# A change to a kernel

A Trainium2 kernel in raw Bass. Each change is traced through the code before it is run; then its result is given, and at the end why.

## The inputs

From the reference program:

~~~python
kernel_name = 'mk_macaron_d2_jaxref_r8_0cad33'
~~~

The reference program's inputs, by name, type and shape:

~~~text
L0_attn_x: float32 [4, 256, 512]
L0_attn_wq: float32 [512, 512]
L0_attn_wk: float32 [512, 128]
L0_attn_wv: float32 [512, 128]
L0_attn_wo: float32 [512, 512]
L0_ffn_gate_w: float32 [8, 512]
L0_ffn_base_w: float32 [512, 512]
L0_ffn_base_b: float32 [512]
L0_ffn_lora_A: float32 [8, 16, 512]
L0_ffn_lora_B: float32 [8, 512, 16]
L1_attn_in_proj_w: float32 [18560, 512]
L1_attn_conv_w: float32 [10240, 1, 4]
L1_attn_conv_b: float32 [10240]
L1_attn_dt_bias: float32 [128]
L1_attn_D: float32 [128]
L1_attn_norm_w: float32 [8192]
L1_attn_out_proj_w: float32 [512, 8192]
L1_ffn_W_gate: float32 [1376, 512]
L1_ffn_W_up: float32 [1376, 512]
L1_ffn_W_down: float32 [512, 1376]
~~~

## The kernel

This version passes the check below. Parts that the changes do not touch are left out, as marked.

~~~python
from contextlib import ExitStack
import numpy as np
import concourse.bass as bass
from concourse import mybir
ALU = mybir.AluOpType
ACT = mybir.ActivationFunctionType
F32 = mybir.dt.float32
F32R = mybir.dt.float32r
BF16 = mybir.dt.bfloat16
AX = mybir.AxisListType
P = 128
B, S, D = 4, 256, 512
KC = D // P
NT = B * S // P
# ... lines 15 to 18 left out
NH, NKV, HD = 32, 8, 16
NQKV = (NH + 2 * NKV) * HD
F = 1376
NF = -(-F // P)
MH, MP, NG, NST = 128, 64, 8, 128
# ... lines 24 to 26 left out
SLOTA, SLOTB = 6, 4
# ... lines 28 to 35 left out
def build(nc, x_in, w0_in, b0_in, lb_in, wqkv_in, wo_in, fa_in, fb_in, ma_in, mb_in, dtw_in, chp_in, cst_in, out):
    ctx = ExitStack()
    top = [-(-nc.sbuf_base // 64) * 64]
    def place(name, shape, dt, at=None):
        size = int(np.prod(shape[1:])) * (2 if dt == BF16 else 4)
        where = top[0] if at is None else at
        t = nc.alloc_sbuf_tensor_at(name, shape, dt, offset=where)
        if at is None:
            top[0] += -(-size // 32) * 32
# ... lines 45 to 56 stand in the diff
    slotA_at = top[0]
    wAh = place("wAh", [P, SLOTA, 512], F32R)
    wAl = place("wAl", [P, SLOTA, 512], F32R)
    slotB_at = top[0]
    wBh = place("wBh", [P, SLOTB, 512], F32R)
    wBl = place("wBl", [P, SLOTB, 512], F32R)
    rawA = place("rawA", [P, SLOTA, 512], F32, slotA_at + SLOTA * 512 * 4)
    rawB = place("rawB", [P, SLOTB, 512], F32, slotB_at + SLOTB * 512 * 4)
    region = top[0]
    wqh = place("wqh", [P, KC, NQKV], F32R, slotA_at)
    wql = place("wql", [P, KC, NQKV], F32R, slotA_at + KC * NQKV * 4)
    woh = place("woh", [P, KC, D], F32R, slotB_at)
    wol = place("wol", [P, KC, D], F32R, slotB_at + KC * D * 4)
    oT_at = top[0]
    worh = place("wo_raw", [P, KC, D], F32)
# ... lines 72 to 74 left out
    w0h = place("w0h", [P, KC, W0], F32R)
    w0l = place("w0l", [P, KC, W0], F32R)
# ... lines 77 to 88 left out
    vv = place("vv", [P, NT, NKV, 3 * HD], F32)
# ... lines 90 to 92 left out
    w0raw = place("w0raw", [P, KC, W0], F32, kT_at)
# ... lines 94 to 112 left out
    def head_bank(k, t):
        if k == 2 and t < 2:
            return 3 + t
        if k == 3 and t in (2, 3):
            return (4, 7)[t - 2]
        return 1
# ... lines 119 to 128 left out
    wqraw = place("wqraw", [P, KC, NQKV], F32, wq_at)
# ... lines 130 to 175 left out
    ps = ctx.enter_context(nc.psum_tensor("ps", [P, 8, 512], F32))
# ... lines 177 to 181 left out
    def sem(name):
        return ctx.enter_context(nc.semaphore(name))
    x_in_s = [sem(f"x_loaded{t}") for t in range(NT)]
    cst_in_s = sem("constants_loaded")
    chp_s = sem("params_loaded")
    w0_s = [sem(f"w0_loaded{kc}") for kc in range(KC)]
    lb_s, wq_s, wo_s, b0_s = (sem(n) for n in ("lb_loaded", "wqkv_loaded", "wo_loaded", "b0_loaded"))
    wres_hi, wres_lo = sem("resident_hi"), sem("resident_lo")
    w0_hi, w0_lo = sem("w0_hi"), sem("w0_lo")
    const_b = sem("bf16_constants")
    pads = sem("pads_cleared")
    x_new = sem("x_tile_updated")
    ln_var, ln_rstd, ln_norm, ln_tp, ln_hi, ln_lo = (
        sem(n) for n in ("ln_variance", "ln_rstd", "ln_normalized", "ln_transposed", "ln_hi", "ln_lo"))
    dve_step = sem("dve_step")
    act_step = sem("act_step")
    l0_bias, l0_mm, l0_max, l0_exp, l0_lw = (sem(n) for n in ("l0_bias", "l0_products", "l0_max", "l0_exp", "l0_lw"))
    l0_lwt, l0_lwhi, l0_lwlo, l0_lora = (sem(n) for n in ("l0_lw_transposed", "l0_lw_hi", "l0_lw_lo", "l0_lora"))
    a_proj, a_v, a_rope, a_qkt, a_qt, a_kt = (
        sem(n) for n in ("a_projected", "a_v_ready", "a_rope_ready", "a_qk_transposed", "a_qT_ready", "a_kT_ready"))
    a_qh, a_ql, a_kh, a_kl, a_pt2, a_tr2 = (
        sem(n) for n in ("a_q_hi", "a_q_lo", "a_k_hi", "a_k_lo", "a_probsT_second_ready", "a_second_transposed"))
    a_s, a_nm, a_exp, a_rc, a_p, a_tr, a_pt, a_pv, a_ohi, a_olo, a_o = (
        sem(n) for n in ("a_scores", "a_negmax", "a_exp", "a_recip", "a_probs", "a_probs_transposed", "a_probsT_ready",
                         "a_pv", "a_out_hi", "a_out_lo", "a_out_projected"))
    rawA_s = [sem(f"rawA_loaded{i}") for i in range(SLOTA)]
    rawB_s = [sem(f"rawB_loaded{i}") for i in range(SLOTB)]
    A_hi, A_lo, B_hi, B_lo = (sem(n) for n in ("wA_hi", "wA_lo", "wB_hi", "wB_lo"))
    f_gu, f_g, f_h, f_hh, f_hl = (
        sem(n) for n in ("f_gate_up", "f_silu", "f_hidden", "f_hidden_hi", "f_hidden_lo"))
    m_dtp, m_dts, m_dtd, m_dtt, m_dA, m_cst, m_csf, m_end, m_u, m_wdt, m_erow, m_ctt, m_ctok, m_scr = (
        sem(n) for n in ("m_dt_product", "m_dt_act", "m_dt_ready", "m_dt_transposed", "m_dA", "m_cumsum", "m_cs_ready",
                         "m_to_chunk_end", "m_chunk_end_decay", "m_end_weights", "m_start_decay", "m_cs_transposed",
                         "m_cs_tokens", "m_scratch_written"))
    m_dttok = sem("m_dt_tokens")
    m_in, m_acc, m_tap, m_conv, m_gate = (
        sem(n) for n in ("m_in_product", "m_conv_start", "m_conv_taps", "m_conv_silu", "m_gate_silu"))
    m_cb, m_cbm, m_exp, m_s, m_tr, m_xdt = (
        sem(n) for n in ("m_cb_product", "m_cb_masked", "m_exp", "m_s", "m_x_transposed", "m_xdt"))
    m_rows = [sem(f"m_rows_loaded{i}") for i in range(2)]
    m_y, m_yx, m_yg, m_yhi, m_ylo, m_sq, m_ss, m_out, m_osum = (
        sem(n) for n in ("m_y", "m_y_skip", "m_y_gated", "m_y_hi", "m_y_lo", "m_sq", "m_sumsq", "m_out_product",
                         "m_out_summed"))
# ... lines 225 to 230 stand in the diff
    m_rstd = sem("m_rstd")
    m_var = sem("m_mean_square")
    ln_shift = sem("ln_shift")
    m_par = sem("m_params")
    out_s = sem("out_stored")
    XB = [0, 0, 8, 16, 24, 24 + NT * NG]
    A0M = 2 * 2 * NF
# ... lines 238 to 240 left out
    B0G = 2 * NF
# ... lines 242 to 244 left out
    OB = 2 * NF
    DN = [0, OB + NT * NG * TPG // 2]
# ... lines 247 to 254 left out
    def ln_tile(k, t):
        return (k, t) if t < NT else (k + 1, t - NT)
    def ln_steps(i, k):
        steps = {1 + j: (k, AHEAD + j) for j in range(NT - AHEAD)}
        if i == 0:
            steps.update({NF + 2 + j: (k + 1, j) for j in range(AHEAD)})
# ... lines 261 to 296 left out
    def after_slot_fill(n, ring):
        return 16 * (n // ring + 1)
    @block.sync
    def _(sp):
# ... lines 301 to 309 stand in the diff
        sp.dma_start(chp[:, :], chp_in).then_inc(chp_s, 16)
        sp.dma_start(wqraw[:, :, :], wqkv_in).then_inc(wq_s, 16)
        sp.dma_start(worh[:, :, :], wo_in).then_inc(wo_s, 16)
        def load_A(n, src, g=0, per=0):
            slot, m = n % SLOTA, n - SLOTA
            if g == 0 and A0G <= m < A0G + 4:
                sp.wait_ge(m_in, chunk_count(0, 2 * (m - A0G) + 1))
            elif A0G <= m and n < A0F + SLOTA:
                sp.wait_ge(m_in, g * (2 * per) + 2 * (m - A0G) + 2)
            elif m == A0M:
                sp.wait_ge(m_dtp, 2)
            elif m >= 0:
                sp.wait_ge(f_gu, m + 1 if m < A0M else 4 * NF + m - A0F + 1)
            sp.dma_start(rawA[:, slot, :], src).then_inc(rawA_s[slot], 16)
        def load_B(n, src, g=0, per=0):
            slot, m = n % SLOTB, n - SLOTB
            if m >= B0F:
                sp.wait_ge(m_out, DN[1] + m - B0F + 1)
            elif m >= B0G or per:
                sp.wait_ge(m_out, g * (NT * per // 2) + OB + NT * ((m - B0G) // 2 + 1))
            elif m >= 0:
                sp.wait_ge(m_out, m + 1)
            sp.dma_start(rawB[:, slot, :], src).then_inc(rawB_s[slot], 16)
        def swiglu_loads(a0, b0, first):
            if first:
                sp.wait_ge(a_o, NT)
            else:
                for u in range(4):
                    load_A(a0 + u, fa_in[u // 2, u % 2])
            for h in range(2):
                for f in range(NF):
                    for u in range(2):
                        n = (h * NF + f) * 2 + u
                        if first or n >= 4:
                            load_A(a0 + n, fa_in[f, u])
                    load_B(b0 + h * NF + f, fb_in[f])
# ... lines 346 to 351 left out
        def mamba_rows(v, g):
            k = g * TPG + v
            if not (isinstance(k, int) and k < 2):
                sp.wait_ge(m_y, 2 * (k - 1) + FREE)
            h = slice(2 * k, 2 * k + 2) if isinstance(k, int) else bass.ds(2 * k, 2)
            sp.dma_start(eb[:, v % 2, :, :, :], scr[h].partition_broadcast(P)).then_inc(m_rows[v % 2], 16)
        def step(v, g, last=False):
# ... lines 359 to 370 left out
        def first_rows(p):
            rows, last = slice(4 * p, 4 * p + 4), slice(4 * p + 1, 4 * p + 4, 2)
            sp.wait_ge(m_csf, p + 1)
            sp.dma_start(scr[:, rows, :], csf[:, rows, :]).then_inc(m_scr, 16)
            sp.wait_ge(m_scr, 16 * (p + 1))
            sp.dma_start(eb[:, 0, :, rows, :], scr[0:2, rows, :].partition_broadcast(P)).then_inc(m_first[p], 16)
            for h in range(2):
                sp.dma_start(eb[:, 0, h, NT + 2 * p:NT + 2 * p + 2, :],
# ... lines 379 to 384 left out
        sp.dma_start(eb[:, 1, :, 0:NT, :], scr[2:4, 0:NT, :].partition_broadcast(P)).then_inc(m_rows[1], 16)
        for h in range(2):
            sp.dma_start(eb[:, 1, h, NT:NT + B, :],
# ... lines 388 to 390 left out
        sp.wait_ge(m_erow, 1)
        sp.dma_start(scr[:, NT:NT + B, :], erow[:, :, :]).then_inc(m_scr, 16)
        sp.wait_ge(m_scr, 48)
# ... lines 394 to 401 left out
        for t in range(NT):
            sp.wait_ge(x_new, XB[5] + NT + t + 1)
            sp.dma_start(ot[:, t, :], x[:, t, :]).then_inc(out_s, 16)
        sp.wait_ge(out_s, 16 * NT)
    @block.gpsimd
    def _(pool):
        nc.gpsimd.memset(vv[:, :, :, :], 0.0).then_inc(pads, 1)
        def layer_rstd(k, t):
            pool.wait_ge(ln_var, 8 * k + t + 1)
            s = t % 2
            nc.gpsimd.tensor_tensor(brs[:, s:s + 1], brs[:, s:s + 1], cst[:, C_POW:C_POW + 1],
                                    ALU.pow).then_inc(ln_rstd, 1)
# ... lines 414 to 417 left out
        for t in range(3):
            layer_rstd(0, t)
        pool.wait_ge(w0_lo, KC)
        split_lo(0, lbl[:, :], lb_raw[:, :], lbh[:, :])
        pool.wait_ge(b0_s, 16)
        nc.gpsimd.tensor_scalar(bh[:, :], bh[:, :], 0.5, None, ALU.mult).then_inc(const_b, 1)
        pool.wait_ge(const_b, 1)
        def bias(i, k):
            for t in range(NT + AHEAD - 3):
                layer_rstd(*ln_tile(k, t + 3))
                if t < NT:
                    pool.wait_ge(ln_norm, 8 * k + t + 1)
                    pool.wait_ge(l0_lw, 8 * i + t + 1)
                    nc.gpsimd.tensor_tensor(x[:, t, :], x[:, t, :], bh[:, :], ALU.add).then_inc(l0_bias, 1)
                if i == 0 and 3 <= t < 7:
                    split_lo(1, wql[:, t - 3, :], wqraw[:, t - 3, :], wqh[:, t - 3, :])
                if i == 0 and 1 <= t < 3:
                    for tt in range(2):
                        nc.gpsimd.memset(kBD[0][:, t - 1, tt, :, :].bitcast(F32), 0.0).then_inc(pads, 1)
# ... lines 437 to 441 left out
        def key_lo(b, j):
            rows = slice(32 * j, 32 * j + 32)
# ... lines 444 to 449 left out
            else:
                pool.wait_ge(pads, PADS)
            nc.gpsimd.tensor_tensor(kk[rows, 1, :, j, :], kT[rows, :, b * S:(b + 1) * S],
                                    kk[rows, 0, :, j, :].bitcast(F32), ALU.subtract).then_inc(a_kl, 1)
        for t in range(NT):
            if t == NT - 1:
                pool.wait_ge(a_proj, NT)
                nc.gpsimd.memset(kBD[1][:, :, :, :, :].bitcast(F32), 0.0).then_inc(pads, 1)
            if AHEAD + 2 <= t + 3 < NT:
                layer_rstd(1, t + 3)
# ... lines 460 to 462 left out
            if t < 2:
                layer_rstd(1, AHEAD + t)
# ... lines 465 to 485 left out
        def lo_A(n, g=0, per=0):
            pool.wait_ge(A_hi, g * per + n + 1)
            slot = n % SLOTA
            nc.gpsimd.tensor_tensor(wAl[:, slot, :], rawA[:, slot, :], wAh[:, slot, :].bitcast(F32),
                                    ALU.subtract).then_inc(A_lo, 1)
# ... lines 491 to 495 left out
        for t in range(3):
            layer_rstd(2, t)
        bias(1, 2)
        def swiglu(i, k, a0, b0):
            steps = ln_steps(i, k)
            layer_rstd(k, AHEAD)
            layer_rstd(k, AHEAD + 1)
            for s in range(2 * NF):
                if s + 2 < 2 * NF or i == 0:
                    lo_A(a0 + 2 * (s + 2))
                    lo_A(a0 + 2 * (s + 2) + 1)
                if s + 1 < 2 * NF:
                    lo_B(b0 + s + 1)
                if s == NF and i == 0:
                    layer_rstd(k + 1, 0)
                    layer_rstd(k + 1, 1)
                if s in steps:
                    kn, t = steps[s]
                    if t % 4 < 2:
                        layer_rstd(kn, t + 2)
# ... lines 516 to 518 left out
        for t in range(AHEAD, NT):
            layer_rstd(4, t)
        lo_B(B0G)
        lo_B(B0G + 1)
        def square(v, g, p):
            pool.wait_ge(m_yg, 2 * (g * TPG + v) + p + 1 + FREE)
            half = slice(512 * p, 512 * p + 512)
# ... lines 526 to 539 left out
        def step(v, g, last=False, first=False):
# ... lines 541 to 552 left out
        def last_rstd(p):
            pool.wait_ge(m_var, NG + p + FREE)
            tiles = slice(4 * p, 4 * p + 4)
            nc.gpsimd.tensor_tensor(rstd[:, tiles], ss[:, tiles], cst[:, C_POW:C_POW + 4],
                                    ALU.pow).then_inc(m_rstd, 1)
        def finish():
            last_rstd(0)
            for t in range(AHEAD):
                layer_rstd(5, t)
# ... lines 562 to 579 left out
    def _(act):
        def layer_hi(k, t, bank):
            act.wait_ge(ln_tp, 8 * k + t + 1)
            nc.scalar.activation(xTh[:, :, t * P:(t + 1) * P], ps[:, bank, :].rearrange("p (k t) -> p k t", k=KC),
# ... lines 584 to 591 left out
        def w0_split(kc):
            act.wait_ge(w0_s[kc], 16)
            nc.scalar.activation(w0h[:, kc, :], w0raw[:, kc, :], ACT.Copy).then_inc(w0_hi, 1)
# ... lines 595 to 607 left out
        def hi_A(n, g=0, per=0):
            act.wait_ge(rawA_s[n % SLOTA], g * (16 * per // SLOTA) + after_slot_fill(n, SLOTA))
            nc.scalar.activation(wAh[:, n % SLOTA, :], rawA[:, n % SLOTA, :], ACT.Copy).then_inc(A_hi, 1)
# ... lines 611 to 613 left out
        def values(t):
            act.wait_ge(a_proj, t + 1)
            act.wait_ge(pads, 1)
            nc.scalar.activation(vv[:, t, :, HD:2 * HD],
# ... lines 618 to 625 left out
        def experts(i, k):
            def head_hi(t):
                layer_hi(*ln_tile(k, t), head_bank(*ln_tile(k, t)))
            def weighted_hi(m):
                n = 8 * i + m
                act.wait_ge(l0_lwt, n + 1)
                if n >= 2:
                    act.wait_ge(l0_lora, n - 1)
                nc.scalar.activation(lwTh[:, n % 2, :], ps[:, 0, 0:P], ACT.Copy).then_inc(l0_lwhi, 1)
            def gate_exp(t):
                act.wait_ge(l0_max, 8 * i + t + 1)
                nc.scalar.activation(e2[:, t % 2, :], v8[:, t % 2, 0:1], ACT.Exp, bias=v8[:, t % 2, 1:2],
                                     scale=-1.0).then_inc(l0_exp, 1)
            for t in range(NT):
                head_hi(t + 1)
                normalise(*ln_tile(k, t + 2))
# ... lines 642 to 647 stand in the diff
                    attention_constants()
                if i == 0 and t == 2:
                    act.wait_ge(wq_s, 16)
                    nc.scalar.activation(wqh[:, :, :], wqraw[:, :, :], ACT.Copy).then_inc(wres_hi, 1)
                if i == 0 and t == 4:
                    act.wait_ge(wo_s, 16)
                    nc.scalar.activation(woh[:, :, :], worh[:, :, :], ACT.Copy).then_inc(wres_hi, 1)
                if i == 1 and 1 <= t <= 4:
# ... lines 656 to 673 stand in the diff
            act.wait_ge(a_kt, 2 * b + 2)
            act.wait_ge(pads, PADS + min(b, 1))
            if b >= 2:
                act.wait_ge(a_s, UNITS * (b - 1))
            nc.scalar.activation(kBD[b % 2][rows, 0, :, j, :], kT[rows, :, b * S:(b + 1) * S],
                                 ACT.Copy).then_inc(a_kh, 1)
        def queries(t):
            act.wait_ge(a_qkt, t + 1)
            for m in range(2):
                nc.scalar.activation((xTh, xTl)[m][:, :, t * P:(t + 1) * P],
# ... lines 684 to 708 left out
        for n in range(N + LAG + 2):
# ... lines 710 to 720 left out
            elif n == N + 4:
                layer_hi(2, 0, head_bank(2, 0))
# ... lines 723 to 747 left out
        def swiglu(i, k, a0, b0):
            steps = ln_steps(i, k)
            for s in range(2 * NF):
                n = 2 * NF * i + s
                if s + 2 < 2 * NF or i == 0:
                    hi_A(a0 + 2 * (s + 2))
                    hi_A(a0 + 2 * (s + 2) + 1)
                if s + 1 < 2 * NF:
                    hi_B(b0 + s + 1)
                act.wait_ge(f_gu, 2 * n + 1)
# ... lines 758 to 763 left out
                if s >= 2:
                    act.wait_ge(m_out, DN[i] + s - 1)
# ... lines 766 to 777 left out
        def fetch_starts(to, g, n):
            heads = slice(2 * TPG * g, 2 * TPG * g + n) if isinstance(g, int) else bass.ds(g * (2 * TPG), n)
# ... lines 780 to 793 left out
        def conv_silu(g, c):
            tile, half = c // 2, slice(512 * (c % 2), 512 * (c % 2) + 512)
# ... lines 796 to 830 left out
        def y_hi(g, v, p):
            k = g * TPG + v
            act.wait_ge(m_yg, 2 * k + p + 1 + FREE)
            act.wait_ge(m_out, g * (NT * TPG // 2) + OB + NT * (v // 2) - 4 + 4 * p)
# ... lines 835 to 837 left out
        def step(v, g, last=False, first=False):
# ... lines 839 to 914 left out
        def dt_act(p, i):
            cols = slice(512 * p, 512 * p + 512)
            if i == 0:
                act.wait_ge(m_dtp, p + 1)
                nc.scalar.activation(dts[:, 0, cols], ps[:, (3, 6)[p], :], ACT.Identity,
# ... lines 920 to 922 left out
            if i == 1:
                nc.scalar.activation(dts[:, 1, cols], dts[:, 0, cols], ACT.Abs).then_inc(m_dts, 1)
            elif i == 2:
                nc.scalar.activation(dts[:, 2, cols], dts[:, 1, cols], ACT.Exp, scale=-1.0).then_inc(m_dts, 1)
            else:
                nc.scalar.activation(dts[:, 1, cols], dts[:, 2, cols], ACT.Ln, bias=1.0).then_inc(m_dts, 1)
# ... lines 929 to 1018 left out
    def _(dve):
# ... lines 1020 to 1024 left out
        def layer_stats(k, t):
            s = t % 2
            if k == 0:
                dve.wait_ge(x_in_s[t], 16)
            else:
                dve.wait_ge(x_new, XB[k] + t + 1)
            link(nc.vector.bn_stats(bst[:, s, :], x[:, t, :]))
            link(nc.vector.bn_aggr(bmv[:, s, :], bst[:, s, :]))
# ... lines 1033 to 1040 left out
        def shift(k, t):
            a, n = t % 2, 8 * k + t
            dve.wait_ge(ln_rstd, n + 1)
            if n >= 2:
                dve.wait_ge(ln_norm, n - 1)
            nc.vector.tensor_scalar(bsh[:, a:a + 1], bmv[:, a, 0:1], brs[:, a:a + 1], -1.0, ALU.mult,
                                    ALU.mult).then_inc(ln_shift, 1)
        def layer_lo(k, t, bank):
            dve.wait_ge(ln_hi, 8 * k + t + 1)
            cols = slice(t * P, (t + 1) * P)
            nc.vector.tensor_tensor(xTl[:, :, cols], ps[:, bank, :].rearrange("p (k t) -> p k t", k=KC),
                                    xTh[:, :, cols].bitcast(F32), ALU.subtract).then_inc(ln_lo, 1)
# ... lines 1053 to 1062 left out
        def statistics(k, t):
            if 8 * k + t >= 2:
                dve.wait_ge(ln_norm, 8 * k + t - 1)
            layer_stats(k, t)
        def add_attention(t):
            dve.wait_ge(a_o, t + 1)
            nc.vector.tensor_tensor(x[:, t, :], ps[:, 0, :], x[:, t, :], ALU.add).then_inc(x_new, 1)
        def experts(i, k):
            def w0_rest(kc):
                dve.wait_ge(w0_hi, kc + 1)
                nc.vector.tensor_tensor(w0l[:, kc, :], w0raw[:, kc, :], w0h[:, kc, :].bitcast(F32),
                                        ALU.subtract).then_inc(w0_lo, 1)
            if i == 0:
# ... lines 1076 to 1087 stand in the diff
                dve.wait_ge(l0_bias, 8 * i + m + 1)
                nc.vector.scalar_tensor_tensor(out=x[:, m, 0:HALF0], in0=ps[:, 2 + m % 3, 0:HALF0], scalar=0.5,
                                               in1=x[:, m, 0:HALF0], op0=ALU.mult, op1=ALU.add)
                nc.vector.scalar_tensor_tensor(out=x[:, m, HALF0:D], in0=ps[:, 5 + m % 3, 0:D - HALF0], scalar=0.5,
                                               in1=x[:, m, HALF0:D], op0=ALU.mult,
                                               op1=ALU.add).then_inc(x_new, 1)
            def weighted_lo(m):
                n = 8 * i + m
                dve.wait_ge(l0_lwhi, n + 1)
                nc.vector.tensor_tensor(lwTl[:, n % 2, :], ps[:, 0, 0:P], lwTh[:, n % 2, :].bitcast(F32),
                                        ALU.subtract).then_inc(l0_lwlo, 1)
            def head_lo(t):
                layer_lo(*ln_tile(k, t), head_bank(*ln_tile(k, t)))
            def gates(t):
                s, bank = t % 2, 5 + t % 3
                logits = ps[:, bank, W0 - E - HALF0:W0 - HALF0]
                dve.wait_ge(l0_mm, 8 * i + t + 1)
                nc.vector.max(v8[:, s, :], logits).then_inc(l0_max, 1)
                dve.wait_ge(l0_max, 8 * i + t + 1)
                link(nc.vector.max_index(i8[:, s, :], v8[:, s, :], logits))
                link(nc.vector.tensor_copy(i8f[:, s, :], i8[:, s, 0:2]))
                iota = cst[:, C_IOTA:C_IOTA + E]
                nc.vector.tensor_scalar(oh[:, s, 0, :], iota, i8f[:, s, 0:1], None, ALU.is_equal)
                dve.wait_ge(l0_exp, 8 * i + t + 1)
                nc.vector.tensor_scalar(dn[:, s, 0:1], e2[:, s, :], 1.0, 0.5, ALU.add, ALU.mult)
                link(nc.vector.tensor_scalar(oh[:, s, 1, :], iota, i8f[:, s, 1:2], e2[:, s, :],
                                             ALU.is_equal, ALU.mult))
                nc.vector.reciprocal(dn[:, s, 1:2], dn[:, s, 0:1])
                link(nc.vector.tensor_tensor(oh[:, s, 2, :], oh[:, s, 0, :], oh[:, s, 1, :], ALU.add))
                if 8 * i + t >= 2:
                    dve.wait_ge(l0_lwt, 8 * i + t - 1)
                nc.vector.scalar_tensor_tensor(
                    out=lw[:, s, :].rearrange("p (e r) -> p e r", e=E),
                    in0=ps[:, bank, D - HALF0:D - HALF0 + E * R].rearrange("p (e r) -> p e r", e=E),
                    scalar=dn[:, s, 1:2], in1=oh[:, s, 2, :].unsqueeze(2).to_broadcast([P, E, R]),
                    op0=ALU.mult, op1=ALU.mult).then_inc(l0_lw, 1)
            for t in range(NT - 1):
                if i == 1 and t == 1:
                    add_attention(NT - 1)
                shift(*ln_tile(k, t + 2))
                head_lo(t + 1)
                statistics(*ln_tile(k, t + 3))
                if t >= 2:
                    update(t - 2)
                if t >= 1:
                    weighted_lo(t - 1)
                gates(t)
            shift(k + 1, 1)
            head_lo(NT)
            statistics(k + 1, 2)
            if i == 0:
                update(NT - 3)
                weighted_lo(NT - 2)
                gates(NT - 1)
                shift(1, 2)
                head_lo(NT + 1)
                statistics(1, 3)
                update(NT - 2)
                weighted_lo(NT - 1)
# ... lines 1147 to 1162 stand in the diff
        def last_update():
            m = NT - 1
            dve.wait_ge(l0_lora, m + 1)
            dve.wait_ge(l0_bias, m + 1)
            nc.vector.scalar_tensor_tensor(out=x[:, m, 0:HALF0], in0=ps[:, 2 + m % 3, 0:HALF0], scalar=0.5,
                                           in1=x[:, m, 0:HALF0], op0=ALU.mult, op1=ALU.add)
            nc.vector.scalar_tensor_tensor(out=x[:, m, HALF0:D], in0=ps[:, 5 + m % 3, 0:D - HALF0], scalar=0.5,
                                           in1=x[:, m, HALF0:D], op0=ALU.mult, op1=ALU.add).then_inc(x_new, 1)
# ... lines 1171 to 1198 left out
        def attention():
# ... lines 1200 to 1230 left out
            for n in range(N + LAG + 4):
# ... lines 1232 to 1259 left out
                if n == N:
                    statistics(2, 0)
                elif n == N + 1:
                    statistics(2, 1)
                elif n == N + 2:
                    shift(2, 0)
                    shift(2, 1)
                elif n == N + 3:
                    statistics(2, 2)
                elif n == N + LAG + 3:
                    layer_lo(2, 0, head_bank(2, 0))
        attention()
        experts(1, 2)
        def swiglu(i, k):
# ... lines 1274 to 1279 left out
            for s in range(2 * NF):
                n = 2 * NF * i + s
# ... lines 1282 to 1285 left out
                dve.wait_ge(f_gu, 2 * n + 2)
# ... lines 1287 to 1299 left out
                    if t % 4 < 2:
                        layer_stats(kn, t + 2)
                if s == NF and i == 0:
                    layer_stats(k + 1, 0)
# ... lines 1304 to 1312 stand in the diff
            if tile < 2:
                at = CP_BC + tile * PBC + which
                per = 2 * PBC
            else:
# ... lines 1317 to 1340 left out
        def scale_x(v, g, p):
            k = g * TPG + v
            dve.wait_ge(m_tr, 2 * k + p + 1)
            h = slice(2 * k, 2 * k + 2) if isinstance(g, int) else bass.ds(2 * k, 2)
# ... lines 1345 to 1370 left out
        def skip(g, v, p):
            k = 2 * (g * TPG + v) + p
            half = slice(512 * p, 512 * p + 512)
# ... lines 1374 to 1377 left out
        def gate(g, v, p):
            k = 2 * (g * TPG + v) + p
            half = slice(512 * p, 512 * p + 512)
# ... lines 1381 to 1384 left out
        def y_lo(g, v, p):
            half = slice(512 * p, 512 * p + 512)
# ... lines 1387 to 1390 left out
        def update(g, t):
# ... lines 1392 to 1394 left out
            nc.vector.scalar_tensor_tensor(out=x[:, t, :], in0=oacc[:, t, :], scalar=rstd[:, t:t + 1],
                                           in1=x[:, t, :], op0=ALU.mult, op1=ALU.add).then_inc(x_new, 1)
        def evacuate(v, g, t):
            j = v // 2
            done = 8 * j + t + 1
            dve.wait_ge(m_out, g * (NT * TPG // 2) + OB + done)
            if j == 0:
                if g > 0:
                    dve.wait_ge(x_new, g * NT + XB[4] + t + 1)
# ... lines 1404 to 1416 left out
        def last_evacuate(t):
            done = 24 + t + 1
            dve.wait_ge(m_out, (NG - 1) * (NT * TPG // 2) + OB + done)
            dve.wait_ge(m_osum, 32 * (NG - 1) + done - 8 + FREE)
            nc.vector.tensor_tensor(oacc[:, t, :], ps[:, FBANK[t], :], oacc[:, t, :], ALU.add).then_inc(m_osum, 1)
        def finish():
# ... lines 1423 to 1430 left out
            for t in range(AHEAD):
                last_evacuate(t)
                update(g, t)
                if t >= 1:
                    shift(5, t - 1)
# ... lines 1436 to 1441 left out
            shift(5, 3)
# ... lines 1443 to 1455 left out
        def step(v, g, last=False, first=False):
# ... lines 1457 to 1520 left out
        def add_down(t):
            nc.vector.scalar_tensor_tensor(out=x[:, t, :], in0=ps[:, t, :], scalar=0.5, in1=x[:, t, :],
                                           op0=ALU.mult, op1=ALU.add).then_inc(x_new, 1)
        def dt_clip(p):
            cols = slice(512 * p, 512 * p + 512)
            dve.wait_ge(m_dts, 4 * p + 4)
            link(nc.vector.scalar_tensor_tensor(out=dts[:, 0, cols], in0=dts[:, 0, cols], scalar=0.0,
                                                in1=dts[:, 1, cols], op0=ALU.max, op1=ALU.add))
            nc.vector.tensor_scalar(dts[:, 0, cols], dts[:, 0, cols], 0.001, 100.0, ALU.max,
                                    ALU.min).then_inc(m_dtd, 1)
        def decay_rate(p):
            dve.wait_ge(m_dttok, p + 1)
            rows = slice(4 * p, 4 * p + 4)
# ... lines 1534 to 1542 left out
        dve.wait_ge(m_out, DN[0] + 2 * NF)
# ... lines 1544 to 1596 left out
    def _(pe):
        def mm(o, l, r, start, end, **kw):
            return nc.tensor.matmul(o, l, r, start=start, stop=end, **kw)
        def product(o, lh, ll, rh, rl, start=True, end=True, **kw):
            passes = [(a, b) for l, r in ((lh, rh), (lh, rl), (ll, rh)) for a, b in zip(l, r)]
            for n, (a, b) in enumerate(passes):
                last = mm(o, a, b, start and n == 0, end and n == len(passes) - 1, **kw)
            return last
        def layer_transpose(k, t, bank, single):
            pe.wait_ge(ln_norm, 8 * k + t + 1)
            need = 8 * k + t + (0 if single else -1)
            if need >= 1:
                pe.wait_ge(ln_lo, need)
            for kc in range(KC):
                last = nc.tensor.transpose(ps[:, bank, kc * P:(kc + 1) * P], work[:, t % 2, kc * P:(kc + 1) * P], ident)
            last.then_inc(ln_tp, 1)
# ... lines 1613 to 1618 stand in the diff
                pe.wait_ge(l0_lwlo, n + 1)
                if n == 0:
                    pe.wait_ge(wres_lo, 1)
                for q, (a, w) in enumerate(((lwTh, lbh), (lwTh, lbl), (lwTl, lbh))):
                    mm(ps[:, 2 + m % 3, 0:HALF0], a[:, n % 2, :], w[:, 0:HALF0], False, q == 2, skip_group_check=True)
                    last = mm(ps[:, 5 + m % 3, 0:D - HALF0], a[:, n % 2, :], w[:, HALF0:D], False, q == 2,
                              skip_group_check=True)
                last.then_inc(l0_lora, 1)
            def weighted(m):
# ... lines 1628 to 1631 left out
                if n == NT:
                    pe.wait_ge(x_new, XB[2] + NT)
                nc.tensor.transpose(ps[:, 0, 0:P], lw[:, n % 2, :], ident).then_inc(l0_lwt, 1)
            def head(t):
                kn, tn = ln_tile(k, t)
                bank = head_bank(kn, tn)
                if bank != 1:
                    pe.wait_ge(x_new, XB[3] + 6)
                layer_transpose(kn, tn, bank, bank == 1)
            def ready(t):
                pe.wait_ge(ln_lo, 8 * k + t + 1)
                pe.wait_ge(x_new, XB[k] + 8 * (k > 0) + t - 2)
            terms = ((0, 0), (0, 1), (1, 0))
            passes = [(a, w, kc) for a, w in terms for kc in range(KC)]
            def expert_product(t, a, w, kc, half, n):
                return mm(ps[:, (2, 5)[half] + t % 3, 0:HALF0], xT(t)[a][kc],
                          (w0h, w0l)[w][:, kc, half * HALF0:(half + 1) * HALF0], n == 0, n == len(passes) - 1)
            for t in range(-1 if i == 0 else 1, NT - i):
# ... lines 1650 to 1656 left out
                elif t < 3:
                    pe.wait_ge(ln_lo, 8 * k + t + 1)
                else:
                    ready(t)
                for n, (a, w, kc) in enumerate(passes):
                    if early and n < KC:
                        pe.wait_ge(w0_hi, kc + 1)
                    elif early and n < 2 * KC:
                        pe.wait_ge(w0_lo, kc + 1)
                    elif early and n == 2 * KC:
                        pe.wait_ge(ln_lo, 1)
# ... lines 1668 to 1675 left out
            if i == 0:
# ... lines 1677 to 1679 left out
                pe.wait_ge(x_new, XB[k] + 6)
# ... lines 1681 to 1685 left out
            else:
# ... lines 1687 to 1689 left out
                for half in (1, 0):
# ... lines 1691 to 1693 left out
                        if half and n == 9:
                            weighted(t - 1)
                        last = expert_product(t, a, w, kc, half, n)
                    if half:
# ... lines 1698 to 1703 stand in the diff
            if m == 0:
                pe.wait_ge(ln_lo, 8 + t + 1)
            xh, xl = xT(t)
            w = slice(384 * m, 384 * m + 384)
            last = product(ps[:, proj_bank(t, m), 0:384], xh, xl, [wqh[:, kc, w] for kc in range(KC)],
                           [wql[:, kc, w] for kc in range(KC)])
            if m == 1:
                last.then_inc(a_proj, 1)
        def project(t):
            project_half(t, 0)
            if t == 1:
                pe.wait_ge(x_new, NT)
            project_half(t, 1)
        def first_expert_tile(k):
            pe.wait_ge(ln_lo, 8 * k + 1)
            xh, xl = xT(0)
            for half in range(2):
                w = slice(half * HALF0, (half + 1) * HALF0)
# ... lines 1722 to 1727 stand in the diff
            pe.wait_ge(act_step, 5)
            def head_transposes(t):
                pe.wait_ge(a_rope, t + 1)
                pe.wait_ge(a_ql, t + 1)
# ... lines 1732 to 1740 left out
            def scores(n, h):
# ... lines 1742 to 1747 left out
                q = (xTh, xTl)[tt][:, r, t * P:(t + 1) * P]
                to = ps[:, score_bank(m), :]
                if qc == 0:
                    mm(to, identb[:, :], negb[:, :, :].rearrange("p j k -> p (j k)"), True, False)
                    mm(to, q, kBD[b % 2][:, 0, tt, :, 0:P], False, False)
                    last = mm(to, q, kBD[b % 2][:, 1, tt, :, 0:P], False, True)
                else:
                    hi, lo = (kBD[b % 2][:, z, tt, 2 * h:2 * h + 2, :].rearrange("p j k -> p (j k)") for z in range(2))
                    mm(to, q, hi, True, False)
                    mm(to, q, lo, False, True)
                    last = mm(to.rearrange("p (j k) -> p j k", j=2)[:, :, P:S], identb[:, :], negb[:, 0:2, :], False, True,
# ... lines 1759 to 1764 left out
            for t in range(NT):
                if AHEAD <= t + 1 < NT:
                    layer_transpose(1, t + 1, 0, True)
# ... lines 1768 to 1772 left out
                if t == 1:
                    layer_transpose(1, 3, 0, True)
# ... lines 1775 to 1778 left out
            for n in range(N + LAG + 3):
# ... lines 1780 to 1796 left out
                if n >= LAG + 1 and (n - LAG - 1) % 4 == 3 and n - LAG - 1 < N:
# ... lines 1798 to 1805 left out
                    for q, (kc, par) in enumerate(terms):
                        for j in range(4):
                            cols = slice(HD, 3 * HD) if par == 0 else slice(0, 2 * HD)
                            last = mm(ps[32 * j:32 * j + 32, 1, 0:256], vv[:, 2 * b + kc, 4 * tt + j, cols],
# ... lines 1810 to 1824 left out
                if n == N + 3:
                    pe.wait_ge(a_exp, UNITS * B)
                    layer_transpose(2, 0, head_bank(2, 0), True)
                elif n == N + 5:
                    layer_transpose(2, 1, head_bank(2, 1), False)
                    first_expert_tile(2)
                if proj_piece(n):
                    t, passes = proj_piece(n)
                    if passes[0] == 0:
                        pe.wait_ge(a_olo, 2 * t + 2)
                        if t >= 1:
                            pe.wait_ge(x_new, XB[2] + t)
                    for q in passes:
                        c = 4 * (t % 2) + q % 4
                        last = mm(ps[:, 0, :], (oTh, oTh, oTl)[q // 4][:, c, :], (woh, wol, woh)[q // 4][:, q % 4, :],
                                  q == 0, q == 11)
                    if passes[-1] == 11:
# ... lines 1842 to 1865 stand in the diff
                pe.wait_ge(m_osum, 32 * NG + FREE)
                pe.wait_ge(m_var, NG + 1 + FREE)
            for s in range(2 * NF + 1):
                n = 2 * NF * i + s
                if s < 2 * NF:
                    half = s // NF
                    if i == 0 and s == 0:
                        first_pair(k, a0)
                        continue
                    if i == 0 and s == 1:
                        pe.wait_ge(x_new, XB[k] + NT)
                    if s % NF == 0:
                        pe.wait_ge(ln_lo, 8 * k + 4 + 4 * half)
                    if s - 1 in steps:
                        kn, t = steps[s - 1]
                        pe.wait_ge(ln_lo, 8 * kn + t + 1)
                    if n >= 2:
                        pe.wait_ge(f_h, n - 1)
                    for u in range(2):
                        na = a0 + 2 * s + u
                        pe.wait_ge(A_lo, na + 1)
                        wh, wl = wA(na)
                        cols = slice(512 * half, 512 * half + 512)
                        last = product(ps[:, 2 * (n % 2) + u, :], wh, wl, [xTh[:, kc, cols] for kc in range(KC)],
                                       [xTl[:, kc, cols] for kc in range(KC)])
                        last.then_inc(f_gu, 1)
                if s in steps:
                    pe.wait_ge(f_g, n)
                    layer_transpose(*steps[s], 2 - 2 * (n % 2), True)
                if s == 2 * NF and i == 0:
                    chunk(0, 0)
                if s >= 1:
                    m = s - 1
                    nb = b0 + m
                    if m % NF == 0 and (m > 0):
                        pe.wait_ge(x_new, XB[k] + 8 + 4)
                    pe.wait_ge(f_hl, n)
                    pe.wait_ge(B_lo, nb + 1)
                    slot = (n - 1) % 2
                    for q in range(4):
                        cols = slice(q * P, (q + 1) * P)
# ... lines 1907 to 1913 stand in the diff
            pe.wait_ge(A_lo, g * NA_G + n + 1)
            if g == 0 and c < 8:
                bank = chunk_bank(g, c)
                if c == 0:
                    pe.wait_ge(f_h, 2 * NF - 1)
                elif c == 2:
                    pe.wait_ge(f_g, 2 * NF)
                elif c == 6:
                    pe.wait_ge(m_dts, 1)
                elif c % 2:
                    pe.wait_ge(ln_lo, 40)
# ... lines 1925 to 1935 left out
            wh, wl = wA(n)
            cols = slice(512 * half, 512 * half + 512)
            return product(ps[:, chunk_bank(g, c), :], wh, wl, [xTh[:, kc, cols] for kc in range(KC)],
                           [xTl[:, kc, cols] for kc in range(KC)])
        def chunk(g, c):
            in_chunk(g, c).then_inc(m_in, 1)
        def bc(g, b):
# ... lines 1943 to 1950 left out
            mm(ps[:, bank, 0:256], bT[:, o:o + P], cT[:, o:o + S], True, True)
            mm(ps[:, bank, 256:384], bT[:, o + P:o + S], cT[:, o + P:o + S], True, True).then_inc(m_cb, 1)
        def transposes(v, g, p):
# ... lines 1954 to 1957 left out
            for t in range(4):
                cols = slice((4 * p + t) * P, (4 * p + t + 1) * P)
                last = nc.tensor.transpose(ps[:, TBANK[p], t * P:(t + 1) * P], xc[:, v % 2, cols], ident)
            last.then_inc(m_tr, 1)
        def y_products(v, g, p):
# ... lines 1963 to 1966 left out
            halves = [(h, slice(MP * h, MP * h + MP)) for h in range(2)]
            for q in range(2):
                b = 2 * p + q
                first, second = slice(q * S, q * S + P), slice(q * S + P, q * S + S)
                for h, rows in halves:
                    mm(ps[rows, YBANK[p], first], xdt[:, 2 * b, rows], eb[:, v % 2, h, 2 * b, :], True, True,
                       tile_position=(0, MP * h))
                for h, rows in halves:
                    mm(ps[rows, YBANK[p], second], xdt[:, 2 * b + 1, rows], eb[:, v % 2, h, 2 * b + 1, :], True, False,
                       tile_position=(0, MP * h))
                for h, rows in halves:
                    last = mm(ps[rows, YBANK[p], second], xo[:, b, rows], eb[:, v % 2, h, NT + b, :], False, True,
                              tile_position=(0, MP * h))
            last.then_inc(m_y, 1)
        def out_products(v, g, half):
# ... lines 1982 to 1986 left out
            for t in range(4 * half, 4 * half + 4):
# ... lines 1988 to 1997 left out
                cols = slice(t * P, (t + 1) * P)
                last = product(ps[:, OBANK[t % 3], :], [yTh[:, q, cols] for q in range(2)],
                               [yTl[:, q, cols] for q in range(2)], [wBh[:, q, :] for q in nb],
                               [wBl[:, q, :] for q in nb])
                last.then_inc(m_out, 1)
        def sum_squares(g, bank):
            pe.wait_ge(m_sq, 2 * TPG * (g + 1) + FREE)
            pe.wait_ge(m_osum, 32 * g + 24 + 6 + FREE)
            for t in range(NT):
                last = mm(ps[:, bank, t:t + 1], sq[:, t * P:(t + 1) * P], ones, True, True)
            last.then_inc(m_ss, 1)
        def step(v, g, last=False, first=False):
# ... lines 2010 to 2038 left out
        def last_out(t, vs):
            cols = slice(t * P, (t + 1) * P)
            nb = [(B0G + v) % SLOTB for v in vs]
            return product(ps[:, FBANK[t], :], [yTh[:, v % 2, cols] for v in vs], [yTl[:, v % 2, cols] for v in vs],
                           [wBh[:, q, :] for q in nb], [wBl[:, q, :] for q in nb], vs[0] == TPG - 2, vs[-1] == TPG - 1)
        def last_squares(p):
# ... lines 2045 to 2050 left out
            for t in range(4 * p, 4 * p + 4):
                total = ps[:, SBANK[p], t - 4 * p:t - 4 * p + 1]
                mm(total, sq[:, t * P:(t + 1) * P], ones, True, False)
                last = mm(total, xdt[:, t, :], ones, False, True)
            last.then_inc(m_ss, 1)
        def finish():
# ... lines 2057 to 2073 left out
            for t in range(4):
                last_out(t, (v,)).then_inc(m_out, 1)
            pe.wait_ge(m_ylo, 2 * k + 2 + FREE)
            last_out(4, (v,)).then_inc(m_out, 1)
# ... lines 2078 to 2080 left out
            for t in range(5, NT):
                pe.wait_ge(m_osum, osum + t - 4)
                last_out(t, (v - 1, v)).then_inc(m_out, 1)
# ... lines 2084 to 2086 left out
        def dt_product(p):
            wh, wl = wA(A0M)
            cols = slice(512 * p, 512 * p + 512)
            product(ps[:, (3, 6)[p], :], wh, wl, [xTh[:, kc, cols] for kc in range(KC)],
                    [xTl[:, kc, cols] for kc in range(KC)]).then_inc(m_dtp, 1)
        def dt_transpose(p):
            pe.wait_ge(m_dtd, p + 1)
            for t in range(4):
                cols = slice((4 * p + t) * P, (4 * p + t + 1) * P)
# ... lines 2096 to 2118 left out
        pe.wait_ge(f_h, 2 * NF)
# ... lines 2120 to 2127 left out
        pe.wait_ge(x_new, XB[4] + NT)
        pe.wait_ge(ln_lo, 40)
# ... lines 2130 to 2235 left out
~~~

## The check

Each version is built for the chip and then run in the instruction-level simulator with its race detector on. The run must end, and the outputs must be finite and agree with the reference within bounds. A version can fail by a data race, a semaphore race, a deadlock, NaN or inf, wrong values, a read of memory that it has not written, or a refusal by the build. The simulator fills memory that was never written with NaN and refuses most reads of bytes that still belong to an earlier tile.

## Change 1, to the kernel above

~~~diff
--- before.py
+++ after.py
@@ -45,12 +45,12 @@
         assert where + size <= nc.sbuf_usable_end, name
         return t
     x = place("x", [P, NT, D], F32)
+    bst = place("bst", [P, 2, 6], F32)
     xTh = place("xTh", [P, KC, NT * P], F32R)
     xTl = place("xTl", [P, KC, NT * P], F32R)
     cst = place("cst", [P, C_END], F32)
     chp = place("chp", [P, CP_END], F32)
     work = place("work", [P, 2, D], F32)
-    bst = place("bst", [P, 2, 6], F32)
     bmv = place("bmv", [P, 2, 2], F32)
     brs = place("brs", [P, 2], F32)
     bsh = place("bsh", [P, 2], F32)
@@ -225,6 +225,7 @@
     m_sqt = sem("m_square")
     m_lsq = sem("m_last_square")
     m_second = sem("m_second_ends_loaded")
+    m_down = sem("last_down_product")
     m_ends = sem("m_end_sums")
     m_first = [sem(f"m_first_rows_loaded{i}") for i in range(2)]
     m_neg = sem("m_decay_exponent")
@@ -301,9 +302,11 @@
         xt = x_in.rearrange("b (c p) d -> p (b c) d", p=P)
         sp.dma_start(x[:, 0, :], xt[:, 0, :]).then_inc(x_in_s[0], 16)
         sp.dma_start(cst[:, :], cst_in).then_inc(cst_in_s, 16)
-        for kc in range(KC):
+        sp.dma_start(w0raw[:, 0, :], w0_in[:, 0, :]).then_inc(w0_s[0], 16)
+        sp.dma_start(x[:, 1, :], xt[:, 1, :]).then_inc(x_in_s[1], 16)
+        for kc in range(1, KC):
             sp.dma_start(w0raw[:, kc, :], w0_in[:, kc, :]).then_inc(w0_s[kc], 16)
-        for t in range(1, NT):
+        for t in range(2, NT):
             sp.dma_start(x[:, t, :], xt[:, t, :]).then_inc(x_in_s[t], 16)
         sp.dma_start(lb_raw[:, :], lb_in).then_inc(lb_s, 16)
         sp.dma_start(bh[:, :], b0_in.partition_broadcast(P)).then_inc(b0_s, 16)
@@ -642,6 +645,7 @@
                 if t >= 1:
                     weighted_hi(t - 1)
                 if i == 1 and t == NT - 1:
+                    head_hi(NT + 1)
                     normalise(k + 1, 2)
                 gate_exp(t)
                 if i == 0 and t == 1:
@@ -656,18 +660,18 @@
                     hi_A(t - 1)
                 if i == 1 and t == 5:
                     hi_B(0)
-            head_hi(NT + 1)
             if i == 0:
+                head_hi(NT + 1)
                 normalise(1, 2)
                 weighted_hi(NT - 1)
                 values(0)
                 head_hi(NT + 2)
                 normalise(1, 3)
             else:
-                weighted_hi(NT - 1)
                 normalise(3, 3)
                 head_hi(NT + 2)
                 head_hi(NT + 3)
+                weighted_hi(NT - 1)
         experts(0, 0)
         def key_hi(b, j):
             rows = slice(32 * j, 32 * j + 32)
@@ -1076,12 +1080,12 @@
                 statistics(k, 0)
                 shift(0, 0)
                 w0_rest(0)
+                statistics(0, 1)
                 w0_rest(1)
                 layer_lo(0, 0, 1)
+                shift(0, 1)
                 w0_rest(2)
-                statistics(0, 1)
                 w0_rest(3)
-                shift(0, 1)
                 statistics(k, 2)
             def update(m):
                 dve.wait_ge(l0_lora, 8 * i + m + 1)
@@ -1147,16 +1151,16 @@
                 shift(1, 3)
             else:
                 weighted_lo(NT - 2)
-                shift(3, 2)
-                gates(NT - 1)
-                head_lo(NT + 1)
-                weighted_lo(NT - 1)
                 statistics(3, 3)
                 update(NT - 3)
+                shift(3, 2)
                 shift(3, 3)
+                head_lo(NT + 1)
+                gates(NT - 1)
+                weighted_lo(NT - 1)
                 head_lo(NT + 2)
+                head_lo(NT + 3)
                 update(NT - 2)
-                head_lo(NT + 3)
                 update(NT - 1)
         dve.wait_ge(cst_in_s, 16)
         experts(0, 0)
@@ -1304,9 +1308,12 @@
                     layer_norm(k + 1, 0)
                     layer_stats(k + 1, 1)
                 if s % NF == NF - 1 and (i, s) != (0, 2 * NF - 1):
-                    dve.wait_ge(m_out, DN[i] + s + 1)
+                    if s < 2 * NF - 1:
+                        dve.wait_ge(m_out, DN[i] + s + 1)
                     for q in range(4):
                         t = 4 * (s // NF) + q
+                        if s == 2 * NF - 1:
+                            dve.wait_ge(m_down, q + 1)
                         nc.vector.scalar_tensor_tensor(out=x[:, t, :], in0=ps[:, 4 + q, :], scalar=0.5, in1=x[:, t, :],
                                                        op0=ALU.mult, op1=ALU.add).then_inc(x_new, 1)
         def param(g, tile, which):
@@ -1613,6 +1620,17 @@
         def xT(t):
             cols = slice(t * P, (t + 1) * P)
             return [xTh[:, kc, cols] for kc in range(KC)], [xTl[:, kc, cols] for kc in range(KC)]
+        def wA(n):
+            s = n % SLOTA
+            v = [w[:, s, :].rearrange("p (k c) -> p k c", k=KC) for w in (wAh, wAl)]
+            return [v[0][:, kc, :] for kc in range(KC)], [v[1][:, kc, :] for kc in range(KC)]
+        def first_gate_up(k, part, u, a0):
+            cols = slice(256 * part, 256 * part + 256)
+            pe.wait_ge(ln_lo, 8 * k + 2 + 2 * part)
+            pe.wait_ge(A_lo, a0 + u + 1)
+            wh, wl = wA(a0 + u)
+            return product(ps[:, u, cols], wh, wl, [xTh[:, kc, cols] for kc in range(KC)],
+                           [xTl[:, kc, cols] for kc in range(KC)])
         def experts(i, k):
             def lora(m):
                 n = 8 * i + m
@@ -1698,6 +1716,10 @@
                         last.then_inc(l0_mm, 1)
                 head(NT + 1)
                 lora(t - 1)
+                first_gate_up(k + 1, 0, 1, 0)
+                for q in (2, 3):
+                    pe.wait_ge(x_new, XB[k + 1] + 6)
+                    layer_transpose(k + 1, q, head_bank(k + 1, q), False)
                 weighted(t)
                 lora(t)
         def project_half(t, m):
@@ -1722,6 +1744,10 @@
                 last = product(ps[:, (2, 5)[half], 0:HALF0], xh, xl, [w0h[:, kc, w] for kc in range(KC)],
                                [w0l[:, kc, w] for kc in range(KC)])
             last.then_inc(l0_mm, 1)
+        pe.wait_ge(pads, 1)
+        zeros = vv[:, 0, :, :].rearrange("p h d -> p (h d)")[:, 0:P]
+        for n in range(8):
+            mm(ps[:, 7, 0:P], zeros, zeros, True, True)
         pe.wait_ge(cst_in_s, 16)
         experts(0, 0)
         def attention():
@@ -1842,24 +1868,10 @@
                         last.then_inc(a_o, 1)
         attention()
         experts(1, 2)
-        def wA(n):
-            s = n % SLOTA
-            v = [w[:, s, :].rearrange("p (k c) -> p k c", k=KC) for w in (wAh, wAl)]
-            return [v[0][:, kc, :] for kc in range(KC)], [v[1][:, kc, :] for kc in range(KC)]
         def first_pair(k, a0):
-            for part in range(2):
-                pe.wait_ge(ln_lo, 8 * k + 2 + 2 * part)
-                cols = slice(256 * part, 256 * part + 256)
-                for u in range(2):
-                    pe.wait_ge(A_lo, a0 + u + 1)
-                    wh, wl = wA(a0 + u)
-                    last = product(ps[:, u, cols], wh, wl, [xTh[:, kc, cols] for kc in range(KC)],
-                                   [xTl[:, kc, cols] for kc in range(KC)])
-                    if part == 0:
-                        pe.wait_ge(x_new, XB[k] + 6)
-                        layer_transpose(k, 2 + u, head_bank(k, 2 + u), False)
-                    else:
-                        last.then_inc(f_gu, 1)
+            first_gate_up(k, 0, 0, a0)
+            for u in range(2):
+                first_gate_up(k, 1, u, a0).then_inc(f_gu, 1)
         def swiglu(i, k, a0, b0):
             steps = ln_steps(i, k)
             if i == 1:
@@ -1907,7 +1919,10 @@
                         last = product(ps[:, 4 + q, :], [hh[:, slot, cols]], [hl[:, slot, cols]],
                                        [wBh[:, nb % SLOTB, :]], [wBl[:, nb % SLOTB, :]],
                                        m % NF == 0, m % NF == NF - 1)
-                    last.then_inc(m_out, 1)
+                        if i == 1 and m == 2 * NF - 1:
+                            last.then_inc(m_down, 1)
+                    if i == 0 or m < 2 * NF - 1:
+                        last.then_inc(m_out, 1)
         def in_chunk(g, c):
             tile, half = c // 2, c % 2
             n = A0G + tile
~~~

### Trace

1. Hunks in diff order.
 - `bst` moves from behind `work` to behind `x`.
 - New semaphore `m_down`.
 - SP: `w0raw` kc 0, then `x` tile 1, then the remaining `w0raw`, then tiles 2 to 7.
 - ACT `experts`: for i == 1, `head_hi(NT + 1)` moves into trip t = 7, before `normalise(k + 1, 2)`. For i == 0 it stays after the loop. `weighted_hi(NT - 1)` moves behind `head_hi(NT + 3)`.
 - DVE prologue: `statistics(0, 1)` and `shift(0, 1)` move earlier.
 - DVE tail for i == 1: reordered; `shift(3, 2)`, `shift(3, 3)` and `head_lo(NT + 1)` now stand before `gates(NT - 1)`.
 - DVE `swiglu`: the last four updates wait on `m_down`.
 - PE: `wA` and the new `first_gate_up` are hoisted. The experts tail gains half a gate/up product in bank 1 and transposes into banks 4 and 7.
 - PE: eight warm-up matmuls on `vv` into bank 7.
 - PE: `first_pair` shortened; the last down product increments `m_down` four times and `m_out` not at all.

2. `bst` is 2*6*4 = 48 bytes, rounded to 64. `xTh`, `xTl`, `cst`, `chp` and `work` rise by 64 bytes, and the top after `bst`'s old place is unchanged. Every one is placed by `top[0]`, so there is no overlap and no growth.

3. SP order. Each `x` tile and each `w0raw` slice has its own semaphore (`x_in_s[t]`, `w0_s[kc]`), so permuting the loads changes no count. Closed.

4. DVE prologue. `statistics(0, 1)` has 8k+t = 1, so it skips the `ln_norm` wait and needs only `x_in_s[1]` at 16. `shift(0, 1)` waits `ln_rstd` 2. The pool runs `for t in range(3): layer_rstd(0, t)` near its start, and rstd(0, 1) needs `ln_var` 2, which the moved statistics now gives earlier on the same queue. Nothing later on DVE is needed, so no cycle arises.

5. Warm-up matmuls. Who writes `zeros` before the read? `nc.gpsimd.memset(vv[:, :, :, :], 0.0).then_inc(pads, 1)` is the first pool instruction, and PE waits `pads` 1. `vv[:, 0]` flattens to 8*48 = 384 columns, of which 0:128 are taken, as lhsT [128,128] and rhs [128,128]. The output is 128 fp32 columns, within one bank. Bank 7's next user is a later PE product with start set. The Trainium skill's TensorE page says MATMULs start and complete in program order, so the overwrite is ordered. ACT writes `vv` in `values` only after `a_proj`, incremented by a later matmul. Legal and ordered.

6. `m_down`. For i = 1, s = 22 (NF = 11), m = 21: q = 0..3 each increment `m_down`, and `m_out` ends at DN[1]+21. Is DN[1]+22 still awaited in the printed lines? ACT waits `DN[i] + s - 1`, at most DN[1]+20. SP's `load_B` reaches DN[1]+18 at n = B0F+21. DVE at s = 21 now skips the `m_out` wait and uses `m_down` q+1. At s = 10 it waits DN[1]+11, which is still produced. While DVE reads bank 4+q, PE writes bank 5+q or higher, so banks are disjoint. Some lines of this loop are left out; the printed ones agree.

7. ACT, i = 1, t = 7: `head_hi(9)` is `layer_hi(3, 1, 1)` and waits `ln_tp` 26. PE's `head(NT + 1)` gives it after the t = 7 products. That transpose needs `ln_norm` 26, which is `normalise(3, 1)`, earlier in the same ACT trip, and `ln_lo` 25, which is `head_lo(NT)` on DVE, before the tail. ACT therefore gets past `head_hi(9)` and reaches `normalise(3, 2)`, which needs `shift(3, 2)`.

8. DVE tail, i = 1, k = 2. The loop `for t in range(NT - 1)` has run gates 0 to 6, so `l0_lw` stands at 8 + 7 = 15. Then follow `shift(3, 1)`, `head_lo(8)`, `statistics(3, 2)` and `weighted_lo(6)`.
 - `statistics(3, 3)` waits `ln_norm` 26 and `x_new` 16+4 = 20. Both are met, and `ln_var` becomes 28.
 - `update(5)` waits `l0_lora` 14 and `l0_bias` 14. The PE line that issues lora(5) is not printed; it is taken as reached.
 - `shift(3, 2)` waits `ln_rstd` 27.
 - `shift(3, 3)` waits `ln_rstd` 28: n = 27, `dve.wait_ge(ln_rstd, n + 1)`.
 - Only afterwards come `head_lo(9)` and `gates(7)`.

9. Question: can the pool give `ln_rstd` 28 before gates(7)? Pool `bias(1, 2)` runs `layer_rstd(*ln_tile(k, t + 3))` at the top of each trip.
 - t = 0: rstd(2, 3), then wait `l0_lw` 9.
 - t = 4: rstd(2, 7), then wait `l0_lw` 13.
 - t = 7: ln_tile(2, 10) = (3, 2), giving `ln_rstd` 27. Then `pool.wait_ge(ln_norm, 24)` and `pool.wait_ge(l0_lw, 8 * i + t + 1)`, which is 16.
 - t = 8: ln_tile(2, 11) = (3, 3), giving `ln_rstd` 28.
 So rstd(3, 3) stands behind the wait for `l0_lw` 16 on one in-order queue. AHEAD's definition is not printed, but if AHEAD were smaller, rstd(3, 3) would only come later still.

10. Who raises `l0_lw` to 16? The only increment printed is the last instruction of `gates`, and its sixteenth is gates(7) of i = 1. In the old tail `gates(NT - 1)` preceded `shift(3, 3)`; now it follows. DVE sits at `ln_rstd` 28 with gates(7) behind it, and the pool sits at `l0_lw` 16 with rstd(3, 3) behind it. Each waits for the other. The unchanged i == 0 tail runs `gates(NT - 1)` before `shift(1, 3)`, so the first call gets through.

11. Could another increment break the cycle? `ln_rstd` counts one per `layer_rstd`, and `n + 1` = 8k+t+1 matches that running count, leaving exactly 27 there. `last_rstd` uses `m_rstd`. No printed line gives a spare.

12. Remaining places. `first_gate_up(3, 0, 1, 0)` writes bank 1 after `ln_lo` 26, so after `head_lo(9)` has read that bank. The transposes into banks 4 and 7 wait `x_new` 22, which is update(5), the last reader of those banks. `weighted(7)` comes after them, and ACT's `weighted_hi(7)` was moved behind `head_hi(11)` to match. These are consistent with each other, but PE stops at `ln_lo` 26, since `head_lo(9)` lies behind the blocked shift.

13. Weighing. The cycle of steps 8 to 10 holds on every schedule, as each queue is in order and no other source exists. Nothing printed before it races, reads unwritten bytes or is illegal. The forecast is a hang in the second experts block: DVE at `shift(3, 3)`, the pool at `l0_lw` 16, and ACT and PE stalled behind them.

Verdict before the run: it deadlocks (chance of passing: 3 in 100).

### Result

The version deadlocked.

~~~text
DeadlockException: Deadlock detected!
simulate(): machine quiescent with 18 timeline(s) still parked — deadlock:
  core 0 I-1362: parked on SemWait { wait: SyncWait { sync_type: semaphore, id: 137, ant_name: Some("l0_lw"), wait_mode: sem_ge_imm, wait_value: Some(16), wait_reg: None }, receive_overhead_ns: 35 }
  core 0 I-16113: parked on SemWait { wait: SyncWait { sync_type: semaphore, id: 130, ant_name: Some("ln_lo"), wait_mode: sem_ge_imm, wait_value: Some(26), wait_reg: None }, receive_overhead_ns: 12 }
  core 0 I-167: parked on SemWait { wait: SyncWait { sync_type: semaphore, id: 179, ant_name: Some("f_gate_up"), wait_mode: sem_ge_imm, wait_value: Some(1), wait_reg: None }, receive_overhead_ns: 0 }
[cut]
~~~

## Trying a fix

Steps 8 to 10 found it. I-1362, waiting for `l0_lw` 16, is the pool in `bias(1, 2)`; I-16113, at `ln_lo` 26, is PE before `first_gate_up`. Moving only `shift(3, 3)` behind `gates(NT - 1)` breaks the cycle and keeps the early `head_lo(NT + 1)`.

~~~diff
--- before.py
+++ after.py
@@ -1155,7 +1155,7 @@
                 update(NT - 3)
                 shift(3, 2)
-                shift(3, 3)
                 head_lo(NT + 1)
                 gates(NT - 1)
+                shift(3, 3)
                 weighted_lo(NT - 1)
                 head_lo(NT + 2)
~~~

`shift(3, 2)` still precedes `gates(7)`, so ACT passes `normalise(3, 2)` and reaches `gate_exp(7)`. `gates(7)` then raises `l0_lw` to 16, the pool gives `ln_rstd` 28, and `shift(3, 3)` follows. PE gets `ln_lo` 26 from `head_lo(9)` beforehand. The remaining risk is in code never reached: `A_lo` 2 rests on left-out lines, and the new bank 1, 4 and 7 uses and `m_down` are untried. The printed waits agree, so passing is likely. Chance of passing: 84 in 100.

The patched version passed the check.

The run confirms the new order in the simulator; the patched version was not run on a chip. The patch cures the fault and gives up only having `shift(3, 3)` ahead of `gates(NT - 1)`. The i == 0 tail already has the safe order. Placing I-1362 at the pool and I-16113 at `first_gate_up` is an inference from the printed waits, since the message names no engine. The wait of DVE for `ln_rstd` 28 does not appear in the part of the message that is printed; the passing patch bears it out. Not all "new bank 1, 4 and 7 uses" were "untried": the warm-up matmuls write bank 7 before the hang. No hunk was tested alone.

## Why change 1 failed

The rule comes from the code: a wait cannot be met if every increment that could meet it stands, on its own in-order queue, behind a wait that only an instruction after the first wait can satisfy. In the kernel before the change, `gates(NT - 1)` preceded `shift(3, 3)`, which protected these lines.

A chip would likely hang too (not run); the Trainium skill's hang page names unsatisfiable semaphore waits.

The trace in hindsight. The forecast was right, by the right cause; steps 8 to 10 decided it. Step 8 took lora(5) as reached although its line is left out, and step 9 leaned on AHEAD without its definition. The printed waits fit both. Step 5's next user of bank 7 rested on unprinted lines, as did part of step 6's loop; the patched version, which keeps those edits, raised no complaint there in the simulator. The trace named no second fault, and the run of the patched version showed none.

To carry over. When a block on one engine is moved ahead of another, list the semaphores that each block waits on and raises, and walk the in-order queue of each engine that gives an awaited increment, to see whether that increment stands, directly or through further engines, behind a wait for the block just postponed.
